# A change to a kernel

A Trainium2 kernel in raw Bass. Each change is traced through the code before it is run; then its result is given, and at the end why.

## The inputs

From the reference program:

~~~python
kernel_name = 'mk_adaln_attn_ffn_d1_seqx_r4_c9ca4f'
~~~

The reference program's inputs, by name, type and shape:

~~~text
x: float32 [4, 512, 512]
fside_BxSxS_0: float32 [4, 512, 512]
cond_512: float32 [4, 128]
L0_cond_w: float32 [512]
L0_cond_u: float32 [512]
L0_attn_ln1_g: float32 [512]
L0_attn_ln1_b: float32 [512]
L0_attn_ln2_g: float32 [512]
L0_attn_ln2_b: float32 [512]
L0_attn_tm_w: float32 [512]
L0_attn_tm_u: float32 [512]
L0_attn_tm_mu_r: float32 [512]
L0_attn_tm_mu_k: float32 [512]
L0_attn_tm_mu_v: float32 [512]
L0_attn_tm_Wr: float32 [512, 512]
L0_attn_tm_Wk: float32 [512, 512]
L0_attn_tm_Wv: float32 [512, 512]
L0_attn_tm_Wout: float32 [512, 512]
L0_attn_cm_mu_r: float32 [512]
L0_attn_cm_mu_k: float32 [512]
L0_attn_cm_Wr: float32 [512, 512]
L0_attn_cm_Wk: float32 [512, 512]
L0_attn_cm_Wv: float32 [512, 512]
L0_cond2_w: float32 [512]
L0_cond2_u: float32 [512]
L0_ffn_gate_w: float32 [32, 512]
L0_ffn_gate_bias: float32 [32]
L0_ffn_fc1_w: float32 [256, 512]
L0_ffn_fc2_w: float32 [512, 256]
L0_ffn_w1: float32 [32, 256, 256]
L0_ffn_w2: float32 [32, 256, 256]
L0_ffn_shared_up_w: float32 [1024, 512]
L0_ffn_shared_down_w: float32 [512, 1024]
~~~

## The kernel

This version passes the check below. Parts that the changes do not touch are left out, as marked.

~~~python
import math
from contextlib import ExitStack
# ... lines 3 to 8 stand in the diff
P = 128
VECTORS = ['cond_w', 'cond2_w', 'cond_u', 'cond2_u', 'tm_u', 'ln1_g', 'ln1_b', 'ln2_g', 'ln2_b',
           'mu_r', 'mu_k', 'mu_v', 'cm_mu_r', 'cm_mu_k']
SQUARES = ['Wr', 'Wk', 'Wv', 'Wout', 'cWr', 'cWk', 'cWv']
KEY_CAP = 30.0
DEN_FLOOR = 1e-8
LN_EPS = 1e-5
ROUTED_SCALE = 2.5
GATE_SHIFT = -math.log(1e-8)
class Steps:
    def __init__(self, eng, sem):
        self.eng, self.sem, self.base, self.n = eng, sem, 0, 0
    def did(self, instruction):
        instruction.then_inc(self.sem, 1)
        self.n += 1
    def wait(self):
        self.eng.wait_ge(self.sem, self.base + self.n)
    def rebase(self, base):
        self.base, self.n = base, 0
def build(nc, A):
    B, C, T = A['xT'].shape
    K = C // P
    E = A['gateT'].shape[1]
    LAT = A['fc1T'].shape[1]
    KL = LAT // P
    INTER = A['w1T'].shape[2]
    KI = INTER // P
    SH = A['upT'].shape[1]
    KS = SH // P
    TT = T // P
    NT = B * TT
    G = 4
    EG = E // G
    TOPG, TOPK = 2, 8
    SLOT_BLOCKS = -(-((B * T * TOPK + E * (P - 1)) // P) // 4) * 4
# ... lines 44 to 49 stand in the diff
    xs_dram = nc.dram_tensor("xs_scratch", [B, C, T], F32).ap()
    ctx = ExitStack()
    with ctx:
        limit = 212800 // 4
        arena = ctx.enter_context(nc.sbuf_tensor("arena", [P, limit], F32))
        psum = ctx.enter_context(nc.psum_tensor("banks", [P, 8, 512], F32))
        top = [0]
        def place(*dims):
            n = math.prod(dims)
            at = top[0]
            top[0] += (n + 7) // 8 * 8
            assert top[0] <= limit, (top[0], limit)
            v = arena[:, at:at + n]
            if len(dims) == 1:
                return v
            names = 'abcd'[:len(dims)]
            return v.rearrange(f"p ({' '.join(names)}) -> p {' '.join(names)}",
                               **{c: d for c, d in zip(names, dims)})
        def sem(name):
            return ctx.enter_context(nc.semaphore(name))
        ones = place(P)
        shift_b = place(2, K)
        small = place(40)
        tf = small[:, 0:4]
        out_scale = small[:, 4:8]
        decay_b = small[:, 8:12]
        eps_col = small[:, 12:13]
        tmu = small[:, 16:20]
        wexp = small[:, 24:32]
        wexp3 = wexp.rearrange("p (w k) -> p w k", w=2)
        condT = small[:, 32:36]
        rest = place(2, K, B)
        over_rest, floors, log_rest, bonus_b, caps = (place(2, K, B) for _ in range(5))
        ini = place(2, 2)
        MIXES = ['mu_r', 'mu_k', 'mu_v', 'cm_mu_r', 'cm_mu_k']
        mix_columns = place(3, len(MIXES), K)
        MUG, RESTG, FIRSTB = (mix_columns[:, n] for n in range(3))
        XN = place(B, K, T)
        kept = top[0]
        W = {n: place(K, C) for n in SQUARES}
# ... lines 90 to 120 left out
        F = place(2, 2, T)
        INV = place(T)
        Q2 = place(2, T)
        ZROW = place(ROW)
        ZEROS, ZEROED = 20, 2 * RING
        RKV = ((0, 1, 2), (3, 4, 7))
        O_BANK = (1, 4, 0, 3)
        def mix_banks(b):
            if b == B - 1:
                return dict(k2=(3, 4, 0, 1), r2=(7, 2, 3, 4), v2=(0, 1, 7, 2))
            return dict(k2=(1, 4, 0, 3), r2=(2, 7, 1, 4), v2=(0, 3, 2, 7))
        def V(name, k):
            return vec[:, VECTORS.index(name), k:k + 1]
        DECAY = psum[:, 6, 0:2 * K * B].rearrange("p (w k b) -> p w k b", w=2, k=K)
        STAT = psum[:, 5, :]
        def dcol_of(table, it):
            return table[:, it['w'], it['k'], bass.ds(it['b'], 1)]
        def column(table, name, k):
            return table[:, MIXES.index(name), k:k + 1]
        def mixed(which):
            return (MIXES[:3], (MR, MK, MV)) if which == 1 else (MIXES[:2:-1], (NK, NR))
        def by_tiles(which, b, n):
            return which == 1 and b == 0 and n == 0
        def squares(which, b):
            return MR if which == 1 and b != 1 else NR
        def bank(n):
            return psum[:, n, :]
        S = {n: sem(n) for n in '''
            params_loaded ones_ready cond_summed cond_ready rest_ready log_exp columns_ready
            keys_clipped keys_exp bonus_exp ev_ready euv_ready fwd_done bwd_done den_ready num_ready inv_ready scaled_by_inv fin_done
            r_sig
            k_loaded0 k_loaded1
            first_x_loaded xa_loaded sigx_ready y_tile
            z1_ready sq1_ready mean1_done var1_done rs1_ready norm1_ready own1_ready mix_tile mix1_ready
            z2_ready sq2_ready mean2_done var2_done rs2_ready norm2_ready own2_ready mix2_ready mix_columns shifts_ready
            r_mm k_mm v_mm o_mm r2_mm k2_mm v2_mm
            r_evac k_evac v_evac o_evac r2_evac k2_evac k2_ready v2_evac
            x_summed
            xnew_ready xnew_sig xs_ready xs_stored0 xs_stored1
            dve_step act_step sp_settled
# ... lines 161 to 168 stand in the diff
        xs_in = [sem(f"xs_in{b}") for b in range(B - 2)]
        y_added = [sem(f"y_added{r}") for r in range(RING)]
        sums_loaded = [[sem(f"sums_loaded{b}_{r}") for r in range(RING)] for b in range(B)]
        def item(i, half, b, k, w, par):
            return dict(i=i, half=half, b=b, k=k, w=w, par=par, prev=None)
        first_items = [item(k, k // 2, 0, k, 0, k % 2) for k in range(K)]
        ORDER = [(1, 0)] + [(0, k) for k in range(K)] + [(1, k) for k in range(1, K)]
        def body_items(b):
            return [item(8 * b + j, 4 * b + j // 2, b - 1 if w else b + 1, k, w, j % 2)
                    for j, (w, k) in enumerate(ORDER)]
        second_items = [item(K + k, (K + k) // 2, 1, k, 0, k % 2) for k in range(K)]
        last_items = [item(8 * (B - 1) + j, 4 * (B - 1) + j // 2, B - 2 + j // K, j % K, 1, j % 2) for j in range(8)]
        def view(dram, b):
            return dram[b].rearrange("(k p) t -> p k t", p=P)
        NB = SLOT_BLOCKS
        NP = NB // 2
        top[0] = kept
        W1 = place(E, KL, INTER)
        top[0] = kept
        XS = place(B, K, T)
        UPW = place(K, SH)
        DOWNW = place(KS, C)
        assert top[0] == kept + E * KL * INTER
        region2 = top[0]
        W2 = place(E, KI, LAT)
        end2 = top[0]
        top[0] = region2
        place(8)
        FG = place(K, LAT + E)
        BIAS = place(E)
        SC = place(NT, E)
        assert top[0] <= region2 + K * T
        SB, SEL, EQ, PRE, RM, CW = (place(NT, E) for _ in range(6))
        M8 = place(NT * G, 8)
        GS, GM, OFF = (place(NT, G) for _ in range(3))
        RK, RE = (place(NT, G, G) for _ in range(2))
        LOWER = place(G, G)
        T8 = place(NT, 8)
        CNT, TOT = (place(NT) for _ in range(2))
        COL, INC = (place(E, NT) for _ in range(2))
        RM2 = place(E, NT)
        MANY = place(E, NT)
        NBK, ENDB, START = (place(E) for _ in range(3))
        EBL = place(NB, E)
        EQ3 = arena[:, top[0] - NB * E:top[0] - NB * E + NT * TOPK * E]\
            .rearrange("p (n j e) -> p n j e", n=NT, j=TOPK)
        EBF = place(NB)
        STRICT = place(P)
        JCOL = place(NT)
        ICOL = place(NB)
        assert top[0] <= end2, (top[0], end2)
        top[0] = kept
        YB = place(B, RING, TT, LAT)
        assert top[0] <= region2
        top[0] = region2
        YL = place(2, KL, T)
        YR = place(NT, LAT)
        assert top[0] <= end2
        top[0] = end2
        HS = place(KS, T)
        hs_end = top[0]
        assert top[0] <= at_keys
        top[0] = at_keys
        XLR = place(NT, ROW)
        rings_end = top[0]
        IDENT = place(P)
        POS = place(NT, TOPK)
        POSU = POS.bitcast(mybir.dt.uint32)
        TOKEN = place(NT)
        SLOT = place(NB)
        EB = place(NB)
        EBU = EB.bitcast(mybir.dt.uint32)
        DEST = place(NB)
        DESTU = DEST.bitcast(mybir.dt.uint32)
        WS = place(NB)
        EQW = place(2, 2, TOPK)
        FC2 = place(KL, C)
# ... lines 246 to 257 stand in the diff
        def ld(sp, dst, name):
# ... lines 259 to 270 stand in the diff
            for q in range(2):
                eng.wait_ge(S[f'xs_stored{q}'], stored(B - 3))
            eng.wait_ge(S['xs_ready'], 4 * B)
        def part2_early_sp(sp, bs):
            if 0 in bs:
                sp.wait_ge(S['v_mm'], 4 * B)
                ld(sp, FG[:, :, 0:LAT], 'fc1T').then_inc(S['fg_loaded'], 16)
                ld(sp, FG[:, :, LAT:], 'gateT').then_inc(S['fg_loaded'], 16)
                sp.dma_start(BIAS, A['bias'].partition_broadcast(P)).then_inc(S['bias_loaded'], 16)
            for q in range(2):
                sp.wait_ge(S[f'xs_stored{q}'], stored(bs[-1]))
            for b in bs:
                sp.dma_start(XS[:, b], view(xs_dram, b)).then_inc(xs_in[b], 16)
        def part2_sp(sp):
            front_done(sp)
            sp.wait_ge(S['sums_zeroed'], 16 * ZEROED)
            down = A['downT'].rearrange("(k p) d -> p k d", p=P)
            sp.dma_start(DOWNW[:, 0:KS - 2], down[:, 0:KS - 2]).then_inc(S['down_loaded'], 16)
            sp.dma_start(DOWNT, down[:, KS - 2:]).then_inc(S['down_loaded'], 16)
            w1 = A['w1T'].rearrange("e (k p) i -> p e k i", p=P)
            w2 = A['w2T'].rearrange("e (k p) i -> p e k i", p=P)
            quarter = E // 4
            sp.wait_ge(S['routed'], 2)
            ld(sp, FC2, 'fc2T').then_inc(S['fc2_loaded'], 16)
            def load_w2(n):
                sp.dma_start(W2[:, n * quarter:(n + 1) * quarter], w2[:, n * quarter:(n + 1) * quarter])\
                  .then_inc(S['w2_loaded'], 16)
            def load_w1(e, n):
                sp.dma_start(W1[:, e:e + n], w1[:, e:e + n]).then_inc(S['w1_loaded'], 16)
            load_w2(0)
            sp.wait_ge(S['up_mm'], KS * 2)
            load_w1(0, quarter)
            load_w1(E - 2, 2)
            load_w2(1)
            sp.wait_ge(S['up_mm'], KS * 2 + KS // 2)
            load_w2(2)
            sp.wait_ge(S['up_mm'], KS * 3)
            load_w1(quarter, quarter // 2)
            load_w2(3)
            sp.wait_ge(S['up_mm'], KS * B)
            load_w1(quarter + quarter // 2, quarter // 2)
            load_w1(2 * quarter, quarter)
            for k in range(0, KS - 2, 2):
# ... lines 314 to 324 stand in the diff
            for r in range(RING):
                sp.wait_ge(y_added[r], 16 * (NB // RING))
                if r == 0:
                    sp.wait_ge(S['m1_mm'], NP)
                load_sums(0, r)
            for b in range(1, B):
                for r in range(RING):
                    load_sums(b, r)
            for b in range(B):
                for m in range(K):
                    sp.wait_ge(S['out_ready'], 4 * b + m + 1)
                    sp.dma_start(view(A['out'], b)[:, m, :], XN[:, b, m]).then_inc(S['out_stored0'], 16)
            sp.wait_ge(S['out_stored0'], 16 * B * K)
        def reached(g):
            groups = NT * TOPK // 4
            order = [of for of, _ in stream()]
            first = len(order) // 6
            done = order[:first + (len(order) - first - 2) * g // groups]
            return done.count('up'), done.count('down')
        def part3_pool(pool):
            front_done(pool)
            pool.wait_ge(S['v2_mm'], 4 * B)
            pool.memset(IDENT, 0.0)
            pool.memset(STRICT, 1.0).then_inc(S['ident_ready'], 1)
            pool.wait_ge(S['ident_ready'], 1)
            pool.affine_select(out=IDENT, in_=IDENT, compare_op=ALU.not_equal, fill=1.0, base=0,
                               pattern=[[-1, P]], channel_multiplier=1)
            pool.affine_select(out=STRICT, in_=STRICT, compare_op=ALU.is_gt, fill=0.0, base=0,
                               pattern=[[1, P]], channel_multiplier=-1)
            pool.iota(JCOL, pattern=[[P, NT]], base=0, channel_multiplier=0, allow_small_or_imprecise_dtypes=True)
            pool.iota(TOKEN, pattern=[[P, NT]], base=0, channel_multiplier=1, allow_small_or_imprecise_dtypes=True)
            pool.iota(SLOT, pattern=[[P, NB]], base=1, channel_multiplier=1, allow_small_or_imprecise_dtypes=True)
            pool.iota(ICOL, pattern=[[1, NB]], base=0, channel_multiplier=0,
                      allow_small_or_imprecise_dtypes=True).then_inc(S['ident_ready'], 1)
            pool.wait_ge(S['routed'], 1)
            pool.wait_ge(S['rows_copied'], NT)
            pool.wait_ge(S['slots_zeroed'], 16 * ZEROS)
            rows_in = slots_in.rearrange("i p d -> (i p) d")
            for n in range(NT):
                if n % TT == 0:
                    pool.wait_ge(S['weighed'], n // TT + 1)
                for j in range(TOPK):
                    if j % 4 == 0:
                        ups, downs = reached((n * TOPK + j) // 4)
                        pool.wait_ge(S['up_mm'], ups)
                        if downs % KS:
                            pool.wait_ge(S['down_step'], (KS - 1) * (downs // KS) + downs % KS)
                        elif downs:
                            pool.wait_ge(S['down_mm'], K * (downs // KS))
                    pool.indirect_dma_start(rows_in, bass.IndirectOffsetOnAxis(ap=POSU[:, n, j:j + 1], axis=0),
                                            XLR[:, n], None).then_inc(S['scattered'], 16)
            pool.wait_ge(S['scattered'], 16 * TOPK * NT)
            pool.wait_ge(S['sums_zeroed'], 16 * ZEROED)
            for i in range(NP):
                pool.wait_ge(S['y_copied'], i + 1)
                pool.wait_ge(S['meta_ready'], i + 1)
                for c in range(2):
                    g = 2 * i + c
                    if g >= RING:
                        pool.wait_ge(y_added[g % RING], 16 * (g // RING))
                    pool.indirect_dma_start(sums[g % RING], bass.IndirectOffsetOnAxis(ap=DESTU[:, g:g + 1], axis=0),
                                            YO[:, i % 4, c], None, compute_op=ALU.add)\
                        .then_inc(y_added[g % RING], 16)
        DOWN_BANK = (2, 3, 4, 7)
        LAG = KS - 2
        def stream():
            for n in range(KS * B + LAG):
                if n < KS * B:
                    yield 'up', n
                if n >= LAG:
                    yield 'down', n - LAG
        EARLY = NT - TT
        AHEAD = EARLY - 3
        FG_BANK = [(3, 4, 0, 1, 7, 2)[n % 6] if n < AHEAD else (5, 6, 3, 4, 7, 2, 5)[n - AHEAD] for n in range(NT)]
        def fg_tiles(pe, tiles):
            for n in tiles:
                b, tt = divmod(n, TT)
                if n == 0:
                    pe.wait_ge(S['fg_loaded'], 32)
                if tt == 0:
                    pe.wait_ge(*((xs_in[b], 16) if b < B - 2 else (S['xs_ready'], 4 * b + 4)))
                if n == EARLY:
                    pe.wait_ge(S['v2_evac'], 4 * B)
                if 6 <= n < AHEAD:
                    pe.wait_ge(S['rows_copied'], n - 5)
                    pe.wait_ge(S['logits_copied'], n - 5)
                if n == AHEAD:
                    pe.wait_ge(S['r2_evac'], 4 * B)
                if n == NT - 1:
                    pe.wait_ge(S['rows_copied'], AHEAD + 1)
                    pe.wait_ge(S['logits_copied'], AHEAD + 1)
                for k in range(K):
                    ins = pe.matmul(bank(FG_BANK[n])[:, 0:LAT + E], XS[:, b, k, tt * P:(tt + 1) * P], FG[:, k],
                                    start=(k == 0), stop=(k == K - 1))
                ins.then_inc(S['fg_mm'], 1)
        def logits(act, tiles):
            for n in tiles:
                act.wait_ge(S['fg_mm'], n + 1)
                act.activation(SC[:, n], bank(FG_BANK[n])[:, LAT:LAT + E], ACT.Copy).then_inc(S['logits_copied'], 1)
# ... lines 424 to 430 stand in the diff
                    for c in range(2)]
        def part2_pe(pe):
            def product(out, w, x, m, kt):
                for k in range(kt):
                    ins = pe.matmul(out, w[:, k, m * P:(m + 1) * P], x[k], start=(k == 0), stop=(k == kt - 1))
                return ins
            def up(n):
                b, m = divmod(n, KS)
                if n == 0:
                    pe.wait_ge(S['up_loaded'], 16)
                if m == 0 and b < B - 2:
                    pe.wait_ge(xs_in[b], 16)
                if n >= 2:
                    pe.wait_ge(S['up_relu'], n - 1)
                product(bank(n % 2), UPW, [XS[:, b, k] for k in range(K)], m, K).then_inc(S['up_mm'], 1)
            def down(n):
                b, k = divmod(n, KS)
                pe.wait_ge(S['up_ready'], n // 2 + 1)
                if n == 0:
                    pe.wait_ge(S['down_loaded'], 32)
                for m in range(K):
                    if k == 0 and b:
                        pe.wait_ge(S['down_evac'], K * (b - 1) + m + 1)
                    ins = pe.matmul(bank(DOWN_BANK[m]), (DOWNW[:, k] if k < KS - 2 else DOWNT[:, k - KS + 2])[:, m * P:(m + 1) * P], HS[:, k],
                                    start=(k == 0), stop=(k == KS - 1))
                    if k == KS - 1:
                        ins.then_inc(S['down_mm'], 1)
                if k < KS - 1:
                    ins.then_inc(S['down_step'], 1)
            fg_tiles(pe, range(AHEAD, NT))
            def ranks():
                pe.wait_ge(S['selected'], 1)
                pe.wait_ge(S['ident_ready'], 2)
                pe.matmul(bank(5), STRICT, SEL.rearrange("p n e -> p (n e)"), start=True, stop=True)
                pe.matmul(bank(6), ones, SEL.rearrange("p n e -> p (n e)"), start=True, stop=True)\
                  .then_inc(S['ranked'], 1)
            for of, n in stream():
                if of == 'up':
                    up(n)
                else:
                    if n == 0:
                        pe.wait_ge(S['rows_copied'], NT)
# ... lines 473 to 487 stand in the diff
                if not (isinstance(i, int) and i < 4):
                    pe.wait_ge(S['h_relu'], i - 3)
                for c in range(2):
                    w = W1C[q % 2][:, c].rearrange("p (k i) -> p k i", k=KL)
# ... lines 492 to 498 stand in the diff
                pe.wait_ge(S['h_ready'], i + 1)
                if not (isinstance(i, int) and i < 2):
                    pe.wait_ge(S['y_copied'], i - 1)
                for c in range(2):
                    for k in range(KI):
                        ins = pe.matmul(bank(6 + q % 2)[:, c * LAT:(c + 1) * LAT], HTB[:, q, c, k],
                                        W2[:, bass.ds(e[c], 1), k].rearrange("p o i -> p (o i)"),
                                        start=(k == 0), stop=(k == KI - 1))
                ins.then_inc(S['m2_mm'], 1)
            def four(h, first):
                for q in range(4):
                    def at(f, d, *more):
# ... lines 511 to 524 stand in the diff
            m1(0, 0, 0)
            four(0, True)
            with pe.Fori(1, NP // 4 - 1) as h:
# ... lines 528 to 538 stand in the diff
            known = experts(i + 2), experts(i + 3)
            m1(i + 3, 3, h)
            m2(i + 2, 2, h, known[0])
            m2(i + 3, 3, h, known[1])
            pe.wait_ge(sums_loaded[0][1], 16)
            for n in range(3 * TT):
                pe.matmul(bank(0)[:, n % TT * P:(n % TT + 1) * P], ones, ones, start=True, stop=True)
            def latent(b):
                pe.wait_ge(S['combined'], b + 1)
                if b >= 2:
                    pe.wait_ge(S['yT_ready'], KL * (b - 1))
                for k in range(KL):
                    for tt in range(TT):
                        ins = pe.transpose(bank(3 + 2 * (b % 2) + k)[:, tt * P:(tt + 1) * P],
                                           YR[:, b * TT + tt, k * P:(k + 1) * P], IDENT)
                    ins.then_inc(S['yT_mm'], 1)
            def fc2(b, between):
                pe.wait_ge(S['yT_ready'], KL * (b + 1))
                for m in range(K):
                    if b:
                        pe.wait_ge(S['out_ready'], 4 * (b - 1) + m + 1)
                    product(bank((7, 0, 1, 2)[m]), FC2, [YL[:, b % 2, k] for k in range(KL)], m, KL)\
                        .then_inc(S['fc2_mm'], 1)
                    if m == 2:
                        between()
            pe.wait_ge(S['y_copied'], NP)
            pe.wait_ge(S['fc2_loaded'], 16)
            latent(0)
            for b in range(B):
                fc2(b, lambda: latent(b + 1) if b + 1 < B else None)
        def part2_act(act, step):
            logits(act, range(EARLY, NT))
            front_done(act)
            act.wait_ge(S['logits_copied'], NT)
            act.activation(SC, SC, ACT.Sigmoid).then_inc(S['sig_ready'], 1)
            def shared(b):
                for m in range(KS):
                    n = KS * b + m
                    act.wait_ge(S['up_mm'], n + 1)
                    if b and m < KS - 1:
# ... lines 579 to 581 left out
                    act.activation(HS[:, m], bank(n % 2), ACT.Relu).then_inc(S['up_relu'], 1)
# ... lines 583 to 589 left out
            def own_w1(i):
                if i >= 2:
                    act.wait_ge(S['m1_mm'], i - 1)
                for c, e in enumerate(experts(i, mybir.EngineType.Activation)):
                    ins = act.activation(W1C[i % 2][:, c], W1[:, bass.ds(e, 1)].rearrange("p o k i -> p (o k i)"), ACT.Copy)
                ins.then_inc(S['w1_copied'], 1)
            def hidden(i):
                h = HTB[:, i % 4].rearrange("p c k s -> p (c k s)")
                act.wait_ge(S['m1_mm'], i + 1)
                if i >= 4:
                    act.wait_ge(S['m2_mm'], i - 3)
                act.activation(h, bank(2 + i % 4), ACT.Relu).then_inc(S['h_relu'], 1)
                act.wait_ge(S['h_relu'], i + 1)
                act.activation(h, h, ACT.Square).then_inc(S['h_ready'], 1)
            act.wait_ge(S['routed'], 2)
            act.wait_ge(S['w1_loaded'], 16 * 8)
            act.wait_ge(S['scattered'], 16 * NT * TOPK)
# ... lines 607 to 609 left out
            for i in range(NP):
                hidden(i)
                if i + 2 < NP:
                    own_w1(i + 2)
            for b in range(B):
                for k in range(KL):
                    act.wait_ge(S['yT_mm'], KL * b + k + 1)
                    if k == 0 and b >= 2:
                        act.wait_ge(S['fc2_mm'], 4 * (b - 1))
                    act.activation(YL[:, b % 2, k], bank(3 + 2 * (b % 2) + k), ACT.Copy).then_inc(S['yT_ready'], 1)
        def part2_dve(dve, step):
            def did(ins):
                step.did(ins)
                step.wait()
            rows(dve, range(AHEAD, NT))
            front_done(dve)
            dve.memset(XLR[:, :, LAT:ROW], 0.0)
# ... lines 627 to 646 left out
            did(dve.tensor_tensor(RE, other, own, ALU.is_equal))
# ... lines 648 to 659 left out
            eighth = T8[:, :, TOPK - 1:TOPK].to_broadcast([P, NT, E])
            dve.tensor_tensor(SEL, SB, eighth, ALU.is_gt)
            did(dve.tensor_tensor(EQ, SB, eighth, ALU.is_equal))
# ... lines 663 to 665 left out
            did(dve.tensor_scalar(CNT, CNT, -1.0, float(TOPK), ALU.mult, ALU.add))
            over = lambda v: v.rearrange("p (n o) -> p n o", o=1).to_broadcast([P, NT, E])
            dve.wait_ge(S['ident_ready'], 2)
            dve.tensor_copy(XLR[:, :, AT_TOKEN:AT_TOKEN + 1], TOKEN.rearrange("p (n o) -> p n o", o=1))
# ... lines 670 to 675 left out
            did(dve.tensor_scalar(COL, bank(6).rearrange("p (n e) -> p e n", n=NT), float(C), None, ALU.mult))
            did(dve.tensor_tensor_scan(flat(INC), flat(RM2), flat(COL), 0.0, ALU.mult, ALU.add))
            total = INC[:, :, NT - 1:NT].to_broadcast([P, E, NT])
            ramp = JCOL.rearrange("p (o j) -> p o j", o=1).to_broadcast([P, E, NT])
            dve.wait_ge(S['ident_ready'], 2)
            did(dve.tensor_tensor(PRE.rearrange("p n e -> p (n e)").rearrange("p (e n) -> p e n", n=NT), total, ramp, ALU.is_gt))
            did(dve.tensor_reduce(NBK, PRE.rearrange("p n e -> p (n e)").rearrange("p (e n) -> p e n", n=NT), AX.X, ALU.add))
            did(dve.tensor_tensor_scan(ENDB, MANY[:, 0:2].rearrange("p a n -> p (a n)"), NBK, 0.0, ALU.mult, ALU.add))
            did(dve.tensor_tensor(START, ENDB, NBK, ALU.subtract))
            did(dve.tensor_scalar(START, START, float(P), 1.0, ALU.mult, ALU.add))
            did(dve.tensor_tensor(INC, INC, COL, ALU.subtract))
            did(dve.tensor_tensor(INC, INC, START.rearrange("p (e o) -> p e o", o=1).to_broadcast([P, E, NT]), ALU.add))
            did(dve.tensor_tensor(SB, bank(5).rearrange("p (n e) -> p n e", n=NT), INC.rearrange("p e n -> p n e"), ALU.add))
            did(dve.tensor_tensor(SB, SB, SEL, ALU.mult))
            PLACES = XLR[:, :, AT_POS:AT_POS + TOPK]
            for n in range(NT):
                ins = dve.max(PLACES[:, n], SB[:, n])
            did(ins)
            dve.tensor_scalar(POSU, PLACES, -1.0, None, ALU.add).then_inc(S['routed'], 1)
            did(dve.tensor_tensor(CW, SEL, SC, ALU.mult))
            did(dve.tensor_reduce(TOT, CW, AX.X, ALU.add))
            did(dve.reciprocal(TOT, TOT))
            did(dve.tensor_scalar(TOT, TOT, ROUTED_SCALE, None, ALU.mult))
            did(dve.tensor_tensor(CW, CW, over(TOT), ALU.mult))
            def weigh(g):
                of = slice(TT * g, TT * (g + 1))
                slot_rows = SB[:, of].rearrange("p n (o e) -> p n o e", o=1).to_broadcast([P, TT, TOPK, E])
                eight = PLACES[:, of].rearrange("p n (j o) -> p n j o", o=1).to_broadcast([P, TT, TOPK, E])
                shares = CW[:, of].rearrange("p n (o e) -> p n o e", o=1).to_broadcast([P, TT, TOPK, E])
                did(dve.tensor_tensor(EQ3[:, of], slot_rows, eight, ALU.is_equal))
                did(dve.tensor_tensor(EQ3[:, of], EQ3[:, of], shares, ALU.mult))
                dve.tensor_reduce(XLR[:, of, AT_W:AT_W + TOPK], EQ3[:, of], AX.X, ALU.add).then_inc(S['weighed'], 1)
            for g in range(B):
                weigh(g)
            ends = ENDB.rearrange("p (o e) -> p o e", o=1).to_broadcast([P, NB, E])
            dve.wait_ge(S['weighed'], NT // TT)
            did(dve.tensor_tensor(EBL, ends, ICOL.rearrange("p (i o) -> p i o", o=1).to_broadcast([P, NB, E]), ALU.is_le))
            did(dve.tensor_reduce(EBF, EBL, AX.X, ALU.add))
            dve.tensor_scalar(EBU, EBF, float(E - 1), None, ALU.min).then_inc(S['routed'], 1)
            down(dve, 0)
            down(dve, 1)
# ... lines 717 to 733 stand in the diff
                dve.wait_ge(S['meta_ready'], i + 1)
                dve.wait_ge(S['m2_mm'], i + 1)
                if i >= 4:
                    for c in range(2):
                        dve.wait_ge(y_added[(2 * i + c) % RING], 16 * ((2 * i - 8 + c) // RING + 1))
                w = WS[:, 2 * i:2 * i + 2].rearrange("p (c o) -> p c o", o=1).to_broadcast([P, 2, LAT])
                dve.tensor_tensor(YO[:, i % 4], bank(6 + i % 2).rearrange("p (c d) -> p c d", c=2), w, ALU.mult)                   .then_inc(S['y_copied'], 1)
            xT(0)
            meta(0)
            xT(1)
            meta(1)
            for i in range(NP):
                if i + 2 < NP:
                    xT(i + 2)
                    meta(i + 2)
                if i >= 1:
                    result(i - 1)
            result(NP - 1)
            def combine(b):
                whole = YR[:, b * TT:(b + 1) * TT]
                for r in range(2):
                    dve.wait_ge(sums_loaded[b][r], 16)
                step.did(dve.tensor_tensor(whole, YB[:, b, 0], YB[:, b, 1], ALU.add))
                dve.wait_ge(sums_loaded[b][2], 16)
                step.wait()
                step.did(dve.tensor_tensor(whole, whole, YB[:, b, 2], ALU.add))
                dve.wait_ge(sums_loaded[b][3], 16)
                step.wait()
                dve.tensor_tensor(whole, whole, YB[:, b, 3], ALU.add).then_inc(S['combined'], 1)
            def out(b):
                for m in range(K):
                    dve.wait_ge(S['fc2_mm'], 4 * b + m + 1)
                    dve.tensor_tensor(XN[:, b, m], XN[:, b, m], bank((7, 0, 1, 2)[m]), ALU.add).then_inc(S['out_ready'], 1)
            combine(0)
            combine(1)
            out(0)
            combine(2)
            out(1)
            combine(3)
            out(2)
            out(3)
        def down_tile(dve, b, m):
            n = K * b + m
            dve.wait_ge(S['down_mm'], n + 1)
            dve.tensor_tensor(XN[:, b, m], XN[:, b, m], bank(DOWN_BANK[m]), ALU.add).then_inc(S['down_evac'], 1)
# ... lines 779 to 783 left out
        def _(sp):
            for q in range(2):
                sp.sem_inc(S[f'xs_stored{q}'], 16)
            sp.dma_start(vec, A['vectors'].rearrange("p (v k) -> p v k", k=K)).then_inc(S['params_loaded'], 16)
            sp.dma_start(condT, A['condT']).then_inc(S['params_loaded'], 16)
            def settle():
                sp.sem_inc(S['sp_settled'], 1)
# ... lines 791 to 805 left out
            def zero_slots(z):
                per = SLOT_BLOCKS // ZEROS
                sp.dma_start(slots_in[bass.ds(z * per, per)].rearrange("i p d -> p i d"),
                             ZROW.rearrange("p (o d) -> p o d", o=1).to_broadcast([P, per, ROW]))\
                  .then_inc(S['slots_zeroed'], 16)
            def zero_sums(r, half):
                tiles = (slice(0, NT // 2), slice(NT // 2, NT + 1))[half]
                sp.dma_start(sums[r].rearrange("(i p) d -> p i d", p=P)[:, tiles],
                             ZROW[:, 0:LAT].rearrange("p (o d) -> p o d", o=1).to_broadcast([P, tiles.stop - tiles.start, LAT]))\
# ... lines 815 to 857 left out
        def _(pool):
# ... lines 859 to 883 left out
            def add_x(b):
                pool.wait_ge(S['z2_ready'], b + 1)
                whole = XN[:, bass.ds(b, 1)].rearrange("p o k t -> p (o k) t")
                pool.dma_start(whole, view(A['xT'], b), accum_op=ALU.add).then_inc(S['x_summed'], 16)
            pool.wait_ge(S['zero_ready'], 1)
            pool.iota(ZROW[:, AT_TOKEN:AT_TOKEN + 1], pattern=[[0, 1]], base=B * T, channel_multiplier=1,
# ... lines 890 to 899 left out
        def _(act):
# ... lines 901 to 907 left out
            act.activation(tf, bank(7)[:, 0:B], ACT.Sigmoid).then_inc(S['cond_ready'], 1)
# ... lines 909 to 924 left out
            def gate_r(b, m):
# ... lines 926 to 928 left out
                act.activation(bank(RKV[m % 2][0]), bank(RKV[m % 2][0]), ACT.Sigmoid).then_inc(S['r_sig'], 1)
            def gate_k(b, m):
                act.wait_ge(S['k_mm'], 4 * b + m + 1)
                act.activation(SIGS[:, m % 2], bank(RKV[m % 2][1]), ACT.Sigmoid, bias=tmu[:, m:m + 1]).then_inc(S['k_evac'], 1)
# ... lines 933 to 970 left out
            def receptance2(b, m):
                act.wait_ge(S['r2_mm'], 4 * b + m + 1)
                act.activation(R2S[:, m], bank(mix_banks(b)['r2'][m]), ACT.Sigmoid).then_inc(S['r2_evac'], 1)
            def key2(b, m):
                act.wait_ge(S['k2_mm'], 4 * b + m + 1)
                act.activation(K2S[:, m], bank(mix_banks(b)['k2'][m]), ACT.Relu).then_inc(S['k2_evac'], 1)
# ... lines 977 to 979 left out
            def sig_new(b):
                for m in range(K):
# ... lines 982 to 984 left out
                    act.activation(xs_out(b, m), XN[:, bass.ds(b, 1), m].rearrange("p o t -> p (o t)"), ACT.Sigmoid).then_inc(S['xnew_sig'], 1)
# ... lines 986 to 1084 left out
        def _(dve):
# ... lines 1086 to 1133 left out
            def xn(b, m):
                return XN[:, bass.ds(b, 1), m].rearrange("p o t -> p (o t)")
            def xn_all(b):
                return XN[:, bass.ds(b, 1)].rearrange("p o k t -> p (o k) t")
# ... lines 1138 to 1198 left out
            def product(b, m):
# ... lines 1200 to 1203 left out
                dve.tensor_tensor(PROD[:, m], SIGS[:, m % 2], bank(RKV[m % 2][0]), ALU.mult).then_inc(S['r_evac'], 1)
                dve.wait_ge(S['v_mm'], 4 * b + m + 1)
                dve.wait_ge(S['r_evac'], 4 * b + m + 1)
                dve.tensor_tensor(PROD[:, m], PROD[:, m], bank(RKV[m % 2][2]), ALU.mult).then_inc(S['v_evac'], 1)
            def y_stage(b, ks=range(K)):
                for k in ks:
# ... lines 1210 to 1215 left out
                    ins = dve.scalar_tensor_tensor(xn(b, k), sig, out_scale[:, bass.ds(b, 1)], xn(b, k),
                                                   ALU.mult, ALU.mult)
                    ins.then_inc(S['y_tile'], 1)
            def residual(b, m):
                dve.wait_ge(S['o_mm'], 4 * b + m + 1)
                dve.tensor_tensor(xn(b, m), xn(b, m), bank(O_BANK[m]), ALU.add).then_inc(S['o_evac'], 1)
# ... lines 1222 to 1255 left out
            def final_a(b, m):
                dve.wait_ge(S['v2_mm'], 4 * b + m + 1)
                dve.wait_ge(S['r2_evac'], 4 * b + m + 1)
                dve.tensor_tensor(R2S[:, m], R2S[:, m], bank(mix_banks(b)['v2'][m]), ALU.mult).then_inc(S['v2_evac'], 1)
# ... lines 1260 to 1263 left out
            def x_side(b, m):
                dve.wait_ge(S['xnew_sig'], 4 * b + m + 1)
                dve.wait_ge(S['fin_done'], side_made(b, m))
                dve.scalar_tensor_tensor(xs_out(b, m), xs_out(b, m), out_scale[:, bass.ds(b, 1)], side(b, m),
# ... lines 1268 to 1362 left out
            rows(dve, range(0, 6))
            mixes(2, B - 1, between=lambda n: rows(dve, range(6 + 3 * n, min(9 + 3 * n, AHEAD))))
# ... lines 1365 to 1371 left out
        def _(pe):
# ... lines 1373 to 1379 left out
            pe.matmul(bank(7)[:, 0:B], ones, condT, start=True, stop=True).then_inc(S['cond_summed'], 1)
            pe.wait_ge(S['ones_ready'], 2)
            def xn(b):
                return XN[:, bass.ds(b, 1)].rearrange("p o k t -> p (o k) t")
# ... lines 1384 to 1399 left out
            def rkv(b, m, between={}):
                later = b > 0
                for n, (name, src, done, evac) in enumerate((('Wr', MR, 'r_mm', 'r_evac'), ('Wk', MK, 'k_mm', 'k_evac'),
# ... lines 1403 to 1412 left out
                    product(bank(RKV[m % 2][n]), W[name], src, m, K, S[done],
# ... lines 1414 to 1416 left out
            def o_proj(b):
# ... lines 1418 to 1420 left out
                for m in range(K):
# ... lines 1422 to 1426 left out
                    product(bank(O_BANK[m]), W['Wout'], PROD, m, K, S['o_mm'])
            def k2(b):
# ... lines 1429 to 1433 left out
                for m in range(K):
                    if last and m < 3:
                        pe.wait_ge(S['rows_copied'], AHEAD - 2 + m)
# ... lines 1437 to 1439 left out
                    product(bank(mix_banks(b)['k2'][m]), W['cWk'], NK, m, K, S['k2_mm'])
            def r2(b):
                pe.wait_ge(S['mix2_ready'], 2 * b + 2)
                for m in range(K):
# ... lines 1444 to 1447 left out
                    product(bank(mix_banks(b)['r2'][m]), W['cWr'], NR, m, K, S['r2_mm'])
            def v2(b, m):
# ... lines 1450 to 1453 left out
                product(bank(mix_banks(b)['v2'][m]), W['cWv'], K2S, m, K, S['v2_mm'])
# ... lines 1455 to 1473 left out
            turn(bank(0), 4)
            var(1, 0)
            pe.wait_ge(S['rs1_ready'], 1)
            turn(bank(3), 4)
# ... lines 1478 to 1521 left out
~~~

## The check

Each version is built for the chip and then run in the instruction-level simulator with its race detector on. The run must end, and the outputs must be finite and agree with the reference within bounds. A version can fail by a data race, a semaphore race, a deadlock, NaN or inf, wrong values, a read of memory that it has not written, or a refusal by the build. The simulator fills memory that was never written with NaN and refuses most reads of bytes that still belong to an earlier tile. The race detector takes semaphore waits and drains, with what follows from them, as order. Queue order serves between TensorE's matmuls and transposes, except in the row-tile case below; on another engine it does not order a compute instruction's write after an earlier compute instruction's read, whatever the distance. It also counts as data races, when nothing orders them, two engines on one PSUM bank and 32-partition quadrant, reads included; two matmuls from different row tiles of one tiling mode into one bank and quadrant; and two Pool instructions in which different Q7 cores both read or both write the same 16 partitions, the cores being counted from each operand's start partition. A wait on an engine's compute instruction covers its earlier compute instructions. Most reads of SBUF or PSUM bytes last written under another tensor's name are refused, padding included.

## Change 1, to the kernel above

~~~diff
--- before.py
+++ after.py
@@ -3,6 +3,7 @@
 import concourse.bass as bass
 from concourse import mybir
 F32 = mybir.dt.float32
+U16 = mybir.dt.uint16
 ALU = mybir.AluOpType
 ACT = mybir.ActivationFunctionType
 AX = mybir.AxisListType
@@ -44,6 +45,7 @@
     assert T == 512 and C == 512 and B == 4 and K == 4
     ROW = LAT + 24
     AT_W, AT_POS, AT_TOKEN = LAT, LAT + TOPK, LAT + 2 * TOPK
+    IN_META = slice(AT_W - LAT, AT_W - LAT + TOPK), slice(AT_POS - LAT, AT_POS - LAT + TOPK), slice(AT_TOKEN - LAT, AT_TOKEN - LAT + 1)
     RING = 4
     slots_in = nc.dram_tensor("slots_in", [SLOT_BLOCKS, P, ROW], F32).ap()
     sums = [nc.dram_tensor(f"sums{r}", [B * T + P, LAT], F32).ap() for r in range(RING)]
@@ -161,8 +163,8 @@
             up_loaded down_loaded down_step fg_loaded bias_loaded fg_mm logits_copied rows_copied sig_ready
             selected ranked routed ident_ready slots_zeroed sums_zeroed zero_ready scattered
             weighed up_mm up_relu up_ready down_mm down_evac w1_loaded w2_loaded
-            xg_loaded0 xg_loaded1 xg_loaded2 xg_loaded3 meta_ready
-            t1_mm xT_copied m1_mm w1_copied h_relu h_ready m2_mm y_copied
+            xg_loaded0 xg_loaded1 xg_loaded2 xg_loaded3 xm_loaded0 xm_loaded1 xm_loaded2 xm_loaded3 meta_ready
+            xT_copied m1_mm w1_copied h_relu h_ready m2_mm y_copied
             combined yT_mm yT_ready fc2_loaded fc2_mm out_ready out_stored0
             '''.split()}
         w_loaded = {n: sem("loaded_" + n) for n in SQUARES}
@@ -246,12 +248,13 @@
         DOWNT = place(2, C)
         after = top[0]
         top[0] = end2
-        XTB = place(2, 2, KL, P)
+        XTB = place(2, KL, 2 * P)
         HTB = place(4, 2, KI, P)
         assert top[0] <= hs_end
         YO = place(4, 2, LAT)
         assert top[0] >= hs_end
-        XGB = place(4, 2, ROW)
+        META = place(4, 2, ROW - LAT)
+        PLANES = place(4, KL * 2 * P).bitcast(U16).rearrange("p q (h k s) -> p q h k s", h=2, k=KL)
         W1C = (place(2, KL * INTER), DOWNT)
         assert top[0] <= rings_end
         top[0] = after
@@ -259,12 +262,16 @@
             return sp.dma_start(dst, A[name].rearrange("(k p) d -> p k d", p=P))
         def pair(dram, i):
             return dram[bass.ds(2 * i, 2)].rearrange("c p d -> p c d")
-        def xg_load(sp, i, q, h):
-            if not (isinstance(i, int) and i < 4):
-                sp.wait_ge(S['t1_mm'], i - 3)
+        def xg_load(sp, i):
+            q = i % 4
+            if i >= 4:
+                sp.wait_ge(S['xT_copied'], i - 3)
                 sp.wait_ge(S['meta_ready'], i - 3)
-                sp.sem_inc(S['sp_settled'], 1)
-            sp.dma_start(XGB[:, q], pair(slots_in, i)).then_inc(S[f'xg_loaded{q}'], 16)
+            rows = slots_in[2 * i:2 * i + 2]
+            sp.dma_start(META[:, q], rows[:, :, LAT:ROW].rearrange("c p d -> p c d")).then_inc(S[f'xm_loaded{q}'], 16)
+            sp.dma_start_transpose(PLANES[:, q].rearrange("p h k s -> p (h k) s"),
+                                   rows.rearrange("c p d -> (c p) d").bitcast(U16)[:, 0:2 * LAT])\
+              .then_inc(S[f'xg_loaded{q}'], 16)
         def stored(b):
             return 16 * (2 * b + 3)
         def front_done(eng):
@@ -314,11 +321,8 @@
                 sp.wait_ge(S['down_step'], (KS - 1) * (B - 1) + k + 2)
                 load_w1(E - KS + k, 2)
             sp.wait_ge(S['scattered'], 16 * NT * TOPK)
-            for i in range(4):
-                xg_load(sp, i, i, 0)
-            with sp.Fori(0, NP // 4 - 1) as h:
-                for q in range(4):
-                    xg_load(sp, 4 * h + q + 4, q, h)
+            for i in range(NP):
+                xg_load(sp, i)
             def load_sums(b, r):
                 sp.dma_start(YB[:, b, r], sums[r][b * T:(b + 1) * T].rearrange("(n p) d -> p n d", p=P))\
                   .then_inc(sums_loaded[b][r], 16)
@@ -424,7 +428,9 @@
         def rows(dve, tiles):
             for n in tiles:
                 dve.wait_ge(S['logits_copied'], n + 1)
-                dve.tensor_copy(XLR[:, n, 0:LAT], bank(FG_BANK[n])[:, 0:LAT]).then_inc(S['rows_copied'], 1)
+                planes = XLR[:, n, 0:LAT].bitcast(U16).rearrange("p (h l) -> p h l", h=2)
+                dve.tensor_copy(planes, bank(FG_BANK[n])[:, 0:LAT].bitcast(U16).rearrange("p (l h) -> p h l", h=2))\
+                   .then_inc(S['rows_copied'], 1)
         def experts(i, engine=mybir.EngineType.PE):
             return [nc.values_load(EBU[0:1, bass.ds(2 * i + c, 1)], engines=(engine,), min_val=0,
                                    max_val=E - 1, skip_runtime_bounds_check_because="the routing caps it")
@@ -473,15 +479,6 @@
                     down(n)
                 if of == 'up' and n == 5:
                     ranks()
-            def t1(i, q, h):
-                pe.wait_ge(S[f'xg_loaded{q}'], 16 * h + 16)
-                if not (isinstance(i, int) and i < 2):
-                    pe.wait_ge(S['xT_copied'], i - 1)
-                for c in range(2):
-                    for k in range(KL):
-                        ins = pe.transpose(bank(q % 2)[:, (c * KL + k) * P:(c * KL + k + 1) * P],
-                                           XGB[:, q, c, k * P:(k + 1) * P], IDENT)
-                ins.then_inc(S['t1_mm'], 1)
             def m1(i, q, h):
                 pe.wait_ge(S['xT_copied'], i + 1)
                 pe.wait_ge(S['w1_copied'], i + 1)
@@ -492,7 +489,7 @@
                     for m in range(KI):
                         for k in range(KL):
                             ins = pe.matmul(bank(2 + q)[:, (c * KI + m) * P:(c * KI + m + 1) * P],
-                                            w[:, k, m * P:(m + 1) * P], XTB[:, q % 2, c, k],
+                                            w[:, k, m * P:(m + 1) * P], XTB[:, q % 2, k, c * P:(c + 1) * P],
                                             start=(k == 0), stop=(k == KL - 1))
                 ins.then_inc(S['m1_mm'], 1)
             def m2(i, q, h, e):
@@ -511,14 +508,11 @@
                         f(4 * h + q + d, (q + d) % 4, h + (q + d) // 4, *more)
                     if not (first and q == 0):
                         known = experts(4 * h + q - 1)
-                    at(t1, 2)
                     at(m1, 1)
                     if not (first and q == 0):
                         at(m2, -1, known)
             pe.wait_ge(S['routed'], 2)
             pe.wait_ge(S['up_relu'], KS * B)
-            t1(0, 0, 0)
-            t1(1, 1, 0)
             pe.wait_ge(S['down_evac'], K * B)
             pe.wait_ge(S['w1_loaded'], 16 * 8)
             pe.wait_ge(S['w2_loaded'], 64)
@@ -528,11 +522,9 @@
                 four(h, False)
             h, i = NP // 4 - 1, NP - 4
             known = experts(i - 1)
-            t1(i + 2, 2, h)
             m1(i + 1, 1, h)
             m2(i - 1, 3, h - 1, known)
             known = experts(i), experts(i + 1)
-            t1(i + 3, 3, h)
             m1(i + 2, 2, h)
             m2(i, 0, h, known[0])
             m2(i + 1, 1, h, known[1])
@@ -717,17 +709,20 @@
             down(dve, 2)
             down(dve, 3)
             def xT(i):
-                dve.wait_ge(S['t1_mm'], i + 1)
+                dve.wait_ge(S[f'xg_loaded{i % 4}'], 16 * (i // 4) + 16)
                 if i >= 2:
                     dve.wait_ge(S['m1_mm'], i - 1)
-                dve.tensor_copy(XTB[:, i % 2].rearrange("p c k s -> p (c k s)"), bank(i % 2)).then_inc(S['xT_copied'], 1)
+                dve.tensor_copy(XTB[:, i % 2].bitcast(U16).rearrange("p k (s h) -> p h k s", h=2), PLANES[:, i % 4])\
+                   .then_inc(S['xT_copied'], 1)
             def meta(i):
                 q, mine = i % 4, slice(2 * i, 2 * i + 2)
+                at_w, at_pos, at_token = IN_META
+                dve.wait_ge(S[f'xm_loaded{q}'], 16 * (i // 4) + 16)
                 places = SLOT[:, mine].rearrange("p (c o) -> p c o", o=1).to_broadcast([P, 2, TOPK])
-                step.did(dve.tensor_tensor(EQW[:, q % 2], XGB[:, q, :, AT_POS:AT_POS + TOPK], places, ALU.is_equal))
-                dve.tensor_copy(DESTU[:, mine].rearrange("p (c o) -> p c o", o=1), XGB[:, q, :, AT_TOKEN:AT_TOKEN + 1])
+                step.did(dve.tensor_tensor(EQW[:, q % 2], META[:, q, :, at_pos], places, ALU.is_equal))
+                dve.tensor_copy(DESTU[:, mine].rearrange("p (c o) -> p c o", o=1), META[:, q, :, at_token])
                 step.wait()
-                step.did(dve.tensor_tensor(EQW[:, q % 2], EQW[:, q % 2], XGB[:, q, :, AT_W:AT_W + TOPK], ALU.mult))
+                step.did(dve.tensor_tensor(EQW[:, q % 2], EQW[:, q % 2], META[:, q, :, at_w], ALU.mult))
                 step.wait()
                 dve.tensor_reduce(WS[:, mine], EQW[:, q % 2], AX.X, ALU.add).then_inc(S['meta_ready'], 1)
             def result(i):
~~~

### Trace

1. The diff, hunk by hunk:
 - A `U16` dtype and `IN_META`, column slices into a row's tail.
 - Semaphores: `xm_loaded0..3` added, `t1_mm` removed.
 - `XTB` becomes `(2, KL, 2*P)`. `XGB` is replaced by `META` and a U16 view `PLANES`.
 - `xg_load` is unrolled: one plain DMA and one DMA transpose per pair. The Fori and its `sp_settled` increments go.
 - `rows` writes each fp32 row into `XLR` as two U16 planes.
 - PE loses `t1` and its calls. `m1` indexes `XTB` as `[q % 2, k, c*P:(c+1)*P]`.
 - DVE `xT` reads `PLANES` instead of banks 0 and 1. `meta` reads `META` behind its own wait.

2. Sizes. `bank(5)` takes `SEL` of `NT*E` columns and NT = 4*4 = 16, which points to E = 32. The old `t1` filled 2*KL*P columns of one bank, so KL is at most 2; KL = 2, LAT = 256, ROW = 280 is the working reading. NB comes from (16384 + 4064)//128 = 159, rounded up to 160, so NP = 80.

3. Space. Old `XTB` has 2*2*2*128 = 1024 words; new has 2*2*256 = 1024. Old `XGB` has 4*2*280 = 2240. `META` has 192 and `PLANES` 4*512 = 2048, again 2240. `W1C` therefore keeps its offset and every assert sees the same `top`.

4. Layout through the transpose. In `rows`, `"p (l h) -> p h l"` takes the PSUM words as halves, and the destination `"p (h l)"` stores U16 column j = h*256 + l. The transpose source is `[256, 560]` cut to `[:, 0:512]`, rows being (c p). With the out view `p (h k) s`, column j = (2h + k)*128 + p goes to partition p, block 2h + k. Since l = k*128 + p, the two agree. `xT` writes through `"p k (s h) -> p h k s"`, so half h of word s is restored with its low half first, as it was taken. `m1` then reads s = c*128 + slot, which is row (c p). Values are exact: a U16 passes the Vector engine's fp32 path unchanged, being below 2^24.

5. Are the operands legal? `rows` reads PSUM in 2-byte elements with step 2; the Trainium skill's PSUM page allows reads of any dtype at a multiple of its element size, and the write goes to SBUF. The `xT` copy has one SBUF source, with a partition dim and three free dims on each side. For the transpose, the DMA page asks for HWDGE, an SBUF destination, a 2-byte dtype, partitions in multiples of 16 and 32-byte alignment: SP issues it, 256 and 512 fit, `place` rounds to 8 words and one `q` is 2048 bytes. That page names bf16 and fp16 as its 2-byte types; uint16 has the right width, and the Trainium skill does not say that the type itself matters. A three-dim destination for a two-dim source is builder behaviour that the printed lines do not settle.

6. Transpose streams. Two transposing streams in flight together would corrupt each other. Every `dma_start_transpose` in the printed lines is issued from SP, so there is one stream; Pool's DMAs are scatters and accumulates without a transpose.

7. Ring reuse by load i. For i = 4, `sp.wait_ge(S['xT_copied'], 1)` and `meta_ready` 1 cover pair 0, the last user of q = 0. For i = 40 both thresholds are 37, covering pair 36; for i = 79 both are 76, covering pair 75. The token copy in `meta` carries no increment, but the later `tensor_reduce` does, and a wait on it covers earlier DVE instructions. RAW: `xT(i)` waits `xg_loaded{q}` at 16*(i//4)+16, hence 16 for i = 3, 176 for i = 40 and 320 for i = 79. `meta` waits `xm_loaded{q}` at the same values. Plain load and transpose have separate semaphores, and one DMA per semaphore is in flight, so no early fill can satisfy a wait.

8. Which orders left with `t1`? DVE used to reach `xT(0)` through `t1_mm`, which followed every `down` matmul on PE. `XTB` lies over `HS`, which those matmuls read. Could `xT(0)` now overwrite `HS` too early? DVE runs `down(dve, 3)` first, and `down_tile` waits `down_mm` at K*b+m+1, up to 16. The sixteenth increment belongs to the last down matmul, so `HS` is free. The body of `down` is left out, and no printed line calls `down_tile`; `down` is its likely user.

9. `META` and `PLANES` start at or above `hs_end` and may overlay `XLR`. SP still waits `scattered` at 16*NT*TOPK before the first load, so the scatters have read `XLR`; that same wait orders the reads of `slots_in`. PE's `up_relu` and `down_evac` waits also remain before `m1(0)`, so banks 0 to 7 keep their protection.

10. `XTB` reuse: `xT(i)` waits `m1_mm` at i-1, so `m1(i-2)` is done; for i = 79 that is 78. PE order in `four` is m1(i+1), m2(i-1). Is there a cycle? m1(2) needs xT(2), which needs m1(0). m2(2) needs `y_copied` 1, from result(0), which DVE runs after meta(3); xT(3) needs m1(1). At the tail, xT(79) needs m1(77), issued before m1(79) on PE, and result(76), queued ahead of it on DVE, needs m2(76), also issued before m1(79). SP's load 79 needs pair 75, already copied. The chain advances.

11. Removed `sp_settled` increments: no printed wait reads that semaphore in this part; whether an omitted line counts it cannot be seen. Three semaphores are added net, and the printed names stay below the 256 on the core, of which some are reserved.

12. NaN on the way? A word of the low plane, seen as F32, joins the low halves of two values. Bits 14 to 7 of the odd one are all ones about once in 256, so around a thousand of the 2048*128 words look like NaN or inf. The only F32 handling is the scatter `XLR[:, n]` to `rows_in`, a same-dtype byte copy without arithmetic. The transpose and `xT` treat the data as U16, and PE reads the rebuilt words. No arithmetic meets those patterns; a simulator that inspects plain copies for NaN would object, which the printed lines do not show.

13. Weighing. No printed access lacks an order, and the index map closes. The riskiest new access is the write of `XTB` over `HS`, closed by `dve.wait_ge(S['down_mm'], n + 1)`; beside it stand the NaN-looking words in the scatter and the builder's view of the transpose shape. The forecast is a pass, with E and H as the remaining doubts.

Verdict before the run: it passes the check (chance of passing: 69 in 100).

### Result

The version produced NaN or inf.

~~~text
NonfiniteError: arena has 73 nan elements, 0.20368303571428573%
~~~

## Trying a fix

Step 12 names this fault. The 73 NaN elements of `arena` at 0.2037% mean a read of 35840 = 128*280 elements, the F32 scatter source `XLR[:, n]`. Both sides of that scatter need an integer view, which moves the same bytes and keeps the planes.

~~~diff
--- before.py
+++ after.py
@@ -364,5 +364,5 @@
             pool.wait_ge(S['rows_copied'], NT)
             pool.wait_ge(S['slots_zeroed'], 16 * ZEROS)
-            rows_in = slots_in.rearrange("i p d -> (i p) d")
+            rows_in = slots_in.rearrange("i p d -> (i p) d").bitcast(mybir.dt.uint32)
             for n in range(NT):
                 if n % TT == 0:
@@ -377,5 +377,5 @@
                             pool.wait_ge(S['down_mm'], K * (downs // KS))
                     pool.indirect_dma_start(rows_in, bass.IndirectOffsetOnAxis(ap=POSU[:, n, j:j + 1], axis=0),
-                                            XLR[:, n], None).then_inc(S['scattered'], 16)
+                                            XLR[:, n].bitcast(mybir.dt.uint32), None).then_inc(S['scattered'], 16)
             pool.wait_ge(S['scattered'], 16 * TOPK * NT)
             pool.wait_ge(S['sums_zeroed'], 16 * ZEROED)
~~~

An integer view has no NaN, and `uint32` keeps the row at 280 elements, so offsets, bytes, cast-free copy and semaphore counts stay the same. The later loads read the planes as U16 and only the finite tail as F32. What remains open is whether the indirect DMA accepts the bitcast destination, and whether the transpose, not reached before, places its blocks as step 4 assumes. A pass is more likely than not. Chance of passing: 77 in 100.

The patched version passed the check.

The pass confirms that the F32 view in the scatter was what the check refused, and that the `uint32` destination builds; the patched version was not run on a chip. The patch only quiets the check: the same bytes move to the same rows. At the scatter it gives up inspection of the row as floats, its F32 tail included; the later load into `META` still reads that tail as F32. The two bitcasts were not tested apart, and the printed lines show no other F32 access to the planes.

## Why change 1 failed

The deciding rule is the check's own: a version fails by NaN or inf. The failing and the patched version differ only in the views of the scatter's two operands, so the runs together show that rule applied to a pure copy, with no arithmetic on the data. Before the change, `rows` wrote whole fp32 values into `XLR`, so the F32 view met only finite numbers.

A chip should not be harmed: the Trainium skill's DMA page calls the default operation memcpy, and no cast occurs with equal dtypes. On a chip: not run.

The trace in hindsight. Step 12 held the fault and did not let it decide. It found the NaN-looking words and named the F32 scatter `XLR[:, n]` to `rows_in`, then wrote "No arithmetic meets those patterns" and left open whether the simulator inspects plain copies. The forecast of a pass needed a checker that looks only at arithmetic, which nothing printed supports: the check lists NaN or inf as a failure without that limit.

The code marks the contrast: the transpose source carries `.bitcast(U16)` and `xT` writes through `XTB[:, i % 2].bitcast(U16)`, but `indirect_dma_start` keeps F32 on both sides. By the step's own odds of one in 256, a scattered tile with 128 * 128 = 16384 low-plane words should hold about 64 such words. Failure was close to certain if copies are inspected, and that deserved the forecast.

The doubt about the transpose in step 5 was not borne out: the patched version keeps it and passed. Step 10 misplaces one instruction: the DVE loop issues `xT(i + 2)` before `result(i - 1)`, so result(76) is queued behind xT(79), and result(75) is the one ahead of it. The chain still advances, since result(75) needs m2(75), which PE issues before m1(79).

To carry over. When a change stores split or permuted bits in a buffer declared F32, list every later access to those bits, pure DMA copies included, and check that each views them as integers wherever the float view could be NaN or inf. This simulator rejects NaN patterns in an F32 copy even where no arithmetic follows.
